# A change to a kernel

A Trainium2 kernel in raw Bass. Each change is traced through the code before it is run; then its result is given, and at the end why.

## The inputs

From the reference program:

~~~python
kernel_name = 'mk_sandwich_d1_jaxref_r8_5a1ea3'
~~~

The reference program's inputs, by name, type and shape:

~~~text
L0_attn_x: float32 [8, 512, 128]
L0_attn_ln_gamma: float32 [128]
L0_attn_ln_beta: float32 [128]
L0_attn_w_qkv: float32 [128, 3072]
L0_attn_w_out: float32 [1024, 128]
L0_ffn_centroids: float32 [8, 128]
L0_ffn_ln_g: float32 [8, 128]
L0_ffn_ln_b: float32 [8, 128]
L0_ffn_w1: float32 [8, 512, 128]
L0_ffn_b1: float32 [8, 512]
L0_ffn_w2: float32 [8, 128, 512]
L0_ffn_b2: float32 [8, 128]
~~~

## The kernel

This version passes the check below. Parts that the changes do not touch are left out, as marked.

~~~python
from contextlib import ExitStack
import numpy as np
import concourse.bass as bass
from concourse import mybir
F32 = mybir.dt.float32
F32R = mybir.dt.float32r
I32 = mybir.dt.int32
U32 = mybir.dt.uint32
ALU = mybir.AluOpType
ACT = mybir.ActivationFunctionType
AX = mybir.AxisListType
B, N, D = 8, 512, 128
H, DH = 16, 64
E, F = 8, 512
P = 128
EPS = 1e-5
SCALE = DH ** -0.5
NP = H // 2
PAIRS = B * NP
KT = N // P
TILES = B * KT
HALF = DH // 2
WC = 2 * P
FC = F // P
LEAD = 3
FIRST_PAIR = -4
# ... lines 27 to 64 stand in the diff
    if n < 0:
        return early.get(n, ())
    return (n + 8,) if n + 8 < PAIRS else ()
def v_made(n):
    return sum(len(v_groups(i)) for i in range(FIRST_PAIR, n))
def clamp(v, top):
    return max(0, min(v, top))
def extra(n):
    b, q = n // NP, n % NP
    if q == 4 and 1 <= b + 2 < B:
        return "x", b + 2
    if q == 0 and 0 <= b - 2 < B:
        return "rank", b - 2
    kind = {3: "o", 6: "xs", 7: "aff"}.get(q)
    return (kind, b - 1) if kind and 0 <= b - 1 < B else None
def max_of(s):
# ... lines 81 to 87 stand in the diff
    with ctx:
        def sem(name):
            return ctx.enter_context(nc.semaphore(name))
        def keep(name, shape, dt=F32):
            return ctx.enter_context(nc.sbuf_tensor(name, shape, dt))
        ident = keep("ident", [P, P])
        ones = keep("ones", [P, P])
        upper = keep("upper", [P, P])
        ones_r = keep("ones_r", [P, P], F32R)
        gbs = keep("gbs", [P, 2])
        minus_half = keep("minus_half", [P, 8])
# ... lines 99 to 118 stand in the diff
        neg_mean = keep("neg_mean", [P, KT])
        var_in = keep("var_in", [P, 2, KT])
        rs = keep("rs", [P, 2, KT])
        nb = keep("nb", [P, 2, KT])
        pst6 = keep("pst6", [P, KT, 6])
        pmv = keep("pmv", [P, KT, 2])
# ... lines 125 to 131 left out
        ra = keep("ra", [P, KT, E])
        rb = keep("rb", [P, KT, E])
        rk = keep("rk", [P, KT + 1, E])
        first = keep("first", [P, KT])
        ohz = keep("ohz", [P, 2 * KT + 1, E])
        oh = ohz[:, KT:2 * KT, :]
        posf = keep("posf", [P, KT])
        pos = keep("pos", [P, KT], U32)
        vals = keep("vals", [P, 2, KT, H * DH])
        late = vals[:, 0, :, :].rearrange("p k n -> p (k n)")
# ... lines 142 to 149 stand in the diff
        wqk_all = at("wqk_all", [P, 2, NP * WC], F32R)
        probs = at("probs", [P, 2, KT, 2, N])
        psums = at("psums", [P, 2, 2, N])
        qk = at("qk", [P, 2, 2, N])
        qk_hi = at("qk_hi", [P, 3, 2, N], F32R)
        qk_lo = at("qk_lo", [P, 2, 2, N], F32R)
        rope_c = at("rope_c", [P, 2, 2, N])
        rope_s = at("rope_s", [P, 2, N])
        rope_w = at("rope_w", [P, 2, N])
        xt = at("xt", [P, N])
        xt_hi = at("xt_hi", [P, 2, N], F32R)
        xt_lo = at("xt_lo", [P, 2, N], F32R)
        xraw = at("xraw", [P, 2, KT, D])
        xn = at("xn", [P, KT, D])
        wv_all = at("wv_all", [P, 2, H * DH], F32R)
        wo_all = at("wo_all", [P, NP, D])
        cs = at("cs", [P, 2, N])
        mxp = at("mxp", [P, 2, KT, P])
        negm = at("negm", [P, 2, N], F32R)
        osb = at("osb", [P, 3, N])
        den_sb = at("den_sb", [P, N])
# ... lines 171 to 173 left out
        rden = at("rden", [P, N])
        onorm = at("onorm", [P, N])
        ot = at("ot", [P, N])
        asb = at("asb", [P, KT, D])
        tm = at("tm", [P, KT, D])
        xq = at("xq", [P, KT, D])
        xst = at("xst", [P, N])
        w_land = probs[:, 0, :, :, :].rearrange("p k h n -> p (k h n)")[:, 0:NP * WC]
# ... lines 182 to 186 left out
        w2s = ff("w2s", [P, E, FC, D])
        rows_in = ff("rows_in", [P, NR, ROW])
        xte = ff("xte", [P, NB, P])
        hcol = ff("hcol", [P, NB, FC, P])
        yrow = ff("yrow", [P, NB, D])
        ores = ff("ores", [P, NB, D])
        fst = ff("fst", [P, NB, 8])
        frs = ff("frs", [P, NB, 2])
        ffn.close()
        bank = [ctx.enter_context(nc.psum_tensor(f"bank{i}", [P, 512], F32)) for i in range(4)]
        st_ps = ctx.enter_context(nc.psum_tensor("st_ps", [P, 2, N], F32))
        mx_ps = ctx.enter_context(nc.psum_tensor("mx_ps", [P, 2, N], F32))
        scr0, scr1, o_ps, out_ps = bank
        h_ps = (mx_ps, st_ps)
        z_ps = o_ps[:, 0:D]
# ... lines 202 to 264 left out
        aff_mm = sem("aff_mm")
        aff_read = sem("aff_read")
        q_mx = sem("q_mx")
        q_ea = sem("q_ea")
        q_oh = sem("q_oh")
# ... lines 270 to 281 stand in the diff
        f_t = sem("f_t")
        f_xte = sem("f_xte")
        f_h = sem("f_h")
        f_r0 = sem("f_r0")
        f_r1 = sem("f_r1")
        f_z = sem("f_z")
# ... lines 288 to 294 stand in the diff
        f_out = [sem(f"f_out{w}") for w in range(NB)]
        def ge(eng, s, v):
            if v is None or isinstance(v, int) and v <= 0:
                return
            eng.wait_ge(s, v)
        def halves(h):
# ... lines 301 to 307 stand in the diff
        x_b = x.rearrange("b (t p) d -> b p t d", p=P)
        out_rows = out.rearrange("b n d -> (b n) d")
        block = ctx.enter_context(nc.Block())
        @block.sync
        def _(sp):
# ... lines 313 to 329 left out
            def rden_in_(m):
                ge(sp, o_norm, m)
                sp.wait_ge(rden_out, 16 * (m + 1))
                for h in range(2):
                    sp.dma_start(rden[halves(h), :], rden_row[h:h + 1, :].to_broadcast([DH, N])).then_inc(rden_in, 16)
# ... lines 335 to 342 left out
            for c in range(4):
                sp.dma_start(w_land[:, c * N:(c + 1) * N], wqk[:, c * N:(c + 1) * N]).then_inc(s_wqk[c], 16)
                if c == 0:
                    sp.dma_start(cs[:, :, :], rope.rearrange("c p n -> p c n")).then_inc(s_const, 16)
            sp.dma_start(wv_land, wv).then_inc(s_wv, 16)
            load_x(1)
# ... lines 349 to 374 stand in the diff
                sp.dma_start(w1st[:, t % NW, :], w1x[bass.ds(e, 1)].rearrange("o p c -> p (o c)")).then_inc(f_w1[t % NW], 16)
            for n in range(FIRST_PAIR, LAST_PAIR):
                b, q = n // NP, n % NP
                m = n - 2
                if q == 1 and 0 <= n and b + 2 < B:
                    load_x(b + 2)
                if q == 2 and 1 <= b <= B:
# ... lines 382 to 392 left out
                if n == 57:
                    sp.wait_ge(av_done, 7 * NP)
                    sp.dma_start(b2s[:, :, :], b2.rearrange("(o e) d -> o e d", o=1).to_broadcast([P, E, D])).then_inc(s_ew, 16)
# ... lines 396 to 401 left out
            for t in range(sum(len(loads_at(n)) for n in range(FIRST_PAIR, LAST_PAIR)), SLOTS):
                load_slot(t)
            for t in range(SLOTS - NB, SLOTS):
                sent(sp, t)
        @block.gpsimd
        def _(pool):
            g = nc.gpsimd
            order = [0]
            def link(ins):
                order[0] += 1
                ins.then_inc(s_gc, 1)
                pool.wait_ge(s_gc, order[0])
            g.memset(ident[:, :], 0.0)
            g.memset(upper[:, :], 1.0)
            g.memset(minus_half[:, :], -0.5)
            g.memset(eps[:, :], EPS)
            link(g.memset(ones[:, :], 1.0))
            g.affine_select(out=ident[:, :], in_=ident[:, :], compare_op=ALU.not_equal, fill=1.0,
                            base=0, pattern=[[-1, P]], channel_multiplier=1).then_inc(s_gconst, 1)
            def rstd_x(b):
                pool.wait_ge(p_v, 2 * KT * (b + 1))
                ge(pool, p_xn, KT * b)
                g.tensor_scalar(pneg[:, :], pmv[:, :, 0], -1.0, None, ALU.mult)
                g.tensor_scalar(pvar[:, :], pmv[:, :, 1], 1.0 + EPS, EPS * EPS, ALU.mult, ALU.add).then_inc(p_g, 1)
                pool.wait_ge(p_g, 2 * b + 1)
                g.tensor_tensor(prs[:, :], pvar[:, :], minus_half[:, 0:KT], ALU.pow).then_inc(p_g, 1)
                pool.wait_ge(p_g, 2 * b + 2)
                g.tensor_tensor(pnb[:, :], pneg[:, :], prs[:, :], ALU.mult).then_inc(p_rstd, 1)
            rstd_x(0)
            g.affine_select(out=upper[:, :], in_=upper[:, :], compare_op=ALU.is_gt, fill=0.0,
                            base=0, pattern=[[1, P]], channel_multiplier=-1)
            def iota(ap, step, cm=0, base_=0):
                return g.iota(ap, [[step, ap.shape[-1]]], base=base_, channel_multiplier=cm,
                              allow_small_or_imprecise_dtypes=True)
            g.memset(pay[:, :, :], 0.0)
            g.memset(fill[:, :], 0.0).then_inc(r_p, 1)
# ... lines 438 to 446 stand in the diff
            iota(part[:, :], 1, cm=1).then_inc(s_gconst, 1)
            def low_x(b):
                pool.wait_ge(p_hi, b + 1)
                g.tensor_tensor(xt_lo[:, b % 2, :], xt[:, :], xt_hi[:, b % 2, :].bitcast(F32), ALU.subtract).then_inc(p_lo, 1)
            def low_weights(c):
                pool.wait_ge(s_whi, c + 1)
                cols = slice(c * N, (c + 1) * N)
                g.tensor_tensor(wqk_all[:, 1, cols], w_land[:, cols], wqk_all[:, 0, cols].bitcast(F32),
                                ALU.subtract).then_inc(s_wlo, 1)
            def low_wv(c):
                pool.wait_ge(s_vhi, c + 1)
                cols = slice(c * N, (c + 1) * N)
                g.tensor_tensor(wv_all[:, 1, cols], wv_land[:, cols], wv_all[:, 0, cols].bitcast(F32),
                                ALU.subtract).then_inc(s_vlo, 1)
# ... lines 461 to 467 left out
            def add_rope(j):
                pool.wait_ge(swap_in, 64 * (j + 1))
                ge(pool, lo_done, j - 1)
                g.tensor_tensor(qk[:, j % 2, :, :], rope_c[:, j % 2, :, :], rope_w[:, :, :], ALU.add).then_inc(rope_added, 1)
            def add_probs(n, half):
                ge(pool, den_mm, n)
                pool.wait_ge(exp_done, 4 * n + 2 * half + 2)
                g.tensor_tensor(psums[:, half, :, :], probs[:, n % 2, 2 * half, :, :], probs[:, n % 2, 2 * half + 1, :, :],
                                ALU.add).then_inc(pool_sum, 1)
            def normalise(m):
# ... lines 478 to 480 left out
                g.tensor_tensor(onorm[:, :], osb[:, m % 3, :], rden[:, :], ALU.mult).then_inc(o_norm, 1)
            def rstd_a(b):
                pool.wait_ge(q_v, 4 * KT * b + 2 * KT)
                g.tensor_scalar(neg_mean[:, :], mv[:, :, 0], -1.0, None, ALU.mult)
                g.tensor_scalar(var_in[:, 0, :], mv[:, :, 1], EPS, None, ALU.add).then_inc(q_g, 1)
                pool.wait_ge(q_g, 4 * b + 1)
                g.tensor_tensor(rs[:, 0, :], var_in[:, 0, :], minus_half[:, 0:KT], ALU.pow).then_inc(q_g, 1)
                pool.wait_ge(q_g, 4 * b + 2)
                g.tensor_tensor(nb[:, 0, :], neg_mean[:, :], rs[:, 0, :], ALU.mult).then_inc(a_rstd, 1)
            def add_x1(b):
# ... lines 491 to 493 left out
                g.tensor_tensor(pay[:, :, X1:X1 + D], xq[:, :, :], tm[:, :, :], ALU.add).then_inc(x1_done, 1)
            def rstd_s(b):
                pool.wait_ge(q_v, 4 * KT * b + 4 * KT)
                both = neg_mean[:, :].rearrange("p (o t) -> p o t", o=1).to_broadcast([P, 2, KT])
                g.tensor_scalar(neg_mean[:, :], mv[:, :, 0], -1.0, None, ALU.mult)
                g.tensor_scalar(var_in[:, 0, :], mv[:, :, 1], EPS, None, ALU.add)
                g.tensor_scalar(var_in[:, 1, :], mv[:, :, 1], 1.0 + EPS, EPS * EPS, ALU.mult, ALU.add).then_inc(q_g, 1)
                pool.wait_ge(q_g, 4 * b + 3)
                g.tensor_tensor(rs[:, :, :], var_in[:, :, :], minus_half[:, :].rearrange("p (o t) -> p o t", o=2), ALU.pow)\
                 .then_inc(q_g, 1)
                pool.wait_ge(q_g, 4 * b + 4)
                g.tensor_tensor(nb[:, :, :], both, rs[:, :, :], ALU.mult).then_inc(x_rstd, 1)
            def scatter(b):
# ... lines 507 to 521 stand in the diff
                    g.tensor_tensor(ores[:, before, :], yrow[:, before, :], rows_in[:, (t - 1) % NR, X1:X1 + D], ALU.add)\
                     .then_inc(f_res, 1)
                    pool.wait_ge(f_res, t)
                    g.indirect_dma_start(out=out_rows,
                                         out_offset=bass.IndirectOffsetOnAxis(
                                             ap=rows_in[:, (t - 1) % NR, TOKEN:TOKEN + 1].bitcast(U32), axis=0),
                                         in_=ores[:, before, :], in_offset=None, bounds_check=B * N - 1,
                                         oob_is_err=False).then_inc(f_out[before], 16)
            for n in range(FIRST_PAIR, LAST_PAIR):
                b, q = n // NP, n % NP
# ... lines 532 to 535 left out
                if q == 3 and 0 <= b and b + 2 < B:
                    rstd_x(b + 2)
                if q == 4 and 0 <= b - 1 < B:
                    rstd_a(b - 1)
                if q == 5 and 0 <= b + 2 < B and b + 2 >= 1:
                    low_x(b + 2)
                if 0 <= n < PAIRS:
                    add_probs(n, 0)
                if q == 1 and 0 <= b - 2 < B:
                    scatter(b - 2)
                if q == 5 and 0 <= b - 1 < B:
                    rstd_s(b - 1)
                if 0 <= n + LEAD < PAIRS:
# ... lines 549 to 560 stand in the diff
                step(t)
        @block.scalar
        def _(act):
            a = nc.scalar
            def high_weights(c):
                act.wait_ge(s_wqk[c], 16)
                cols = slice(c * N, (c + 1) * N)
                a.activation(wqk_all[:, 0, cols], w_land[:, cols], ACT.Copy).then_inc(s_whi, 1)
            def high_wv(c):
                act.wait_ge(s_wv, 16)
                cols = slice(c * N, (c + 1) * N)
                a.activation(wv_all[:, 0, cols], wv_land[:, cols], ACT.Copy).then_inc(s_vhi, 1)
            def norm_x(b):
                act.wait_ge(p_rstd, b + 1)
                ge(act, p_tr, b)
                for t in range(KT):
                    a.activation(xn[:, t, :], xraw[:, b % 2, t, :], ACT.Identity, bias=pnb[:, t:t + 1],
                                 scale=prs[:, t:t + 1]).then_inc(p_xn, 1)
            def turn_x(b):
# ... lines 580 to 583 left out
                a.activation(xt[:, :], scr1[:, :], ACT.Identity, bias=gbs[:, 1:2], scale=gbs[:, 0:1]).then_inc(p_xt, 1)
            def high_x(b):
                act.wait_ge(p_xt, b + 1)
                ge(act, qk_proj, 2 * NP * (b - 1))
                ge(act, v_proj, NP * (b - 1))
                a.activation(xt_hi[:, b % 2, :], xt[:, :], ACT.Copy).then_inc(p_hi, 1)
            def copy_v(G):
                act.wait_ge(v_proj, G + 1)
                b, half, t = G // 8, G % 8 // KT, G % KT
                ge(act, av_done, NP * (b - 1))
                a.activation(vals[:, b % 2, t, half * N:(half + 1) * N], scr0[:, :], ACT.Copy).then_inc(v_read, 1)
# ... lines 595 to 617 left out
            def copy_out(b):
                act.wait_ge(out_mm, NP * (b + 1))
                ge(act, o_tr, b)
                a.activation(ot[:, :], out_ps[:, :], ACT.Copy).then_inc(ot_done, 1)
            def copy_a(b):
                act.wait_ge(o_tr, b + 1)
                a.activation(asb[:, :, :], scr1[:, :].rearrange("p (t d) -> p t d", d=D), ACT.Copy).then_inc(a_copied, 1)
            def norm_a(b):
# ... lines 626 to 628 left out
                for t in range(KT):
                    a.activation(tm[:, t, :], asb[:, t, :], ACT.Identity, bias=nb[:, 0, t:t + 1],
                                 scale=rs[:, 0, t:t + 1]).then_inc(tm_done, 1)
            def norm_s(b):
                act.wait_ge(x_rstd, b + 1)
                for t in range(KT):
                    a.activation(pay[:, t, XS:XS + D], pay[:, t, X1:X1 + D], ACT.Identity, bias=nb[:, 0, t:t + 1],
                                 scale=rs[:, 0, t:t + 1]).then_inc(xs_done, 1)
            def norm_h(b):
                for t in range(KT):
                    a.activation(pay[:, t, XH:XH + D], pay[:, t, X1:X1 + D], ACT.Identity, bias=nb[:, 1, t:t + 1],
# ... lines 640 to 646 left out
                a.activation(ea[:, :], am[:, :], ACT.Exp, scale=-1.0).then_inc(q_ea, 1)
            def step(t):
                if 0 <= t + 2 < SLOTS:
                    u, w = (t + 2) % NB, (t + 2) % NW
                    act.wait_ge(f_t, t + 3)
                    act.wait_ge(f_w1[w], 16 * ((t + 2) // NW + 1))
# ... lines 653 to 663 stand in the diff
            high_weights(0)
            norm_x(0)
            act.wait_ge(s_gconst, 1)
            a.activation(ones_r[:, :], ones[:, :], ACT.Copy).then_inc(s_onesr, 1)
            turn_x(0)
            high_x(0)
            high_wv(0)
# ... lines 671 to 674 left out
            for n in range(FIRST_PAIR, LAST_PAIR):
                b, q = n // NP, n % NP
# ... lines 677 to 679 left out
                if q == 5 and 1 <= b + 2 < B:
# ... lines 681 to 688 left out
                if q == 3 and 0 <= b - 1 < B:
                    copy_out(b - 1)
                if q == 6 and 0 <= b - 1 < B:
                    norm_s(b - 1)
                if q == 0 and 0 <= b - 2 < B:
# ... lines 694 to 700 left out
                if q == 4 and 0 <= b - 1 < B:
                    norm_a(b - 1)
                if q == 6 and 0 <= b - 1 < B:
# ... lines 704 to 706 left out
                if q == 6 and 0 <= b - 1 < B:
                    copy_xs(b - 1)
                if q == 3 and 0 <= b - 1 < B:
                    copy_a(b - 1)
                if q == 4 and 1 <= b + 2 < B:
                    turn_x(b + 2)
                if q == 3 and 0 <= b and b + 2 < B:
# ... lines 714 to 719 left out
        def _(dve):
            v = nc.vector
            steps = [0]
            def link(ins):
                steps[0] += 1
                ins.then_inc(r_v, 1)
                dve.wait_ge(r_v, steps[0])
            def stats_of(tiles_, six, two, own, done):
                for t in range(KT):
                    v.bn_stats(six[:, t, :], tiles_[t]).then_inc(own, 1)
                dve.wait_ge(own, done + KT)
                for t in range(KT):
                    v.bn_aggr(two[:, t, :], six[:, t, :]).then_inc(own, 1)
# ... lines 733 to 740 left out
            def stats_s(b):
                dve.wait_ge(x1_done, b + 1)
                stats_of([pay[:, t, X1:X1 + D] for t in range(KT)], st6, mv, q_v, 4 * KT * b + 2 * KT)
            def rope_products(j, t):
# ... lines 745 to 748 left out
                v.tensor_tensor(rope_s[:, t, :], ps[:, :], cs[:, 1, :], ALU.mult).then_inc(rope_read, 1)
                v.tensor_tensor(rope_c[:, j % 2, t, :], ps[:, :], cs[:, 0, :], ALU.mult).then_inc(rope_read, 1)
            def low_qk(j):
                dve.wait_ge(hi_done, j + 1)
                ge(dve, st_mm, 4 * (j - 1))
                v.tensor_tensor(qk_lo[:, j % 2, :, :], qk[:, j % 2, :, :], qk_hi[:, j % 3, :, :].bitcast(F32),
                                ALU.subtract).then_inc(lo_done, 1)
            def maxima(j, qt):
# ... lines 757 to 759 left out
                v.tensor_reduce(mxp[:, j % 2, qt, 0:P:DH], mx_ps[:, :, :], AX.X, ALU.max).then_inc(max_read, 1)
            def recip(m):
                dve.wait_ge(den8_in, 16 * (m + 1))
                ge(dve, rden_out, 16 * m)
                v.tensor_reduce(dsum[:, :], den8[:, :, :].rearrange("p a c -> p c a"), AX.X, ALU.add).then_inc(den_added, 1)
                dve.wait_ge(den_added, m + 1)
                v.reciprocal(rden8[:, :], dsum[:, :]).then_inc(den_recip, 1)
            def over(ap, n):
                return ap.rearrange("p (e o) -> p e o", o=1).to_broadcast([P, ap.shape[-1], n])
            def under(ap, n):
                return ap.rearrange("p (o e) -> p o e", o=1).to_broadcast([P, n, ap.shape[-1]])
            def choose(b):
# ... lines 772 to 774 left out
                v.tensor_reduce(am[:, :], af[:, :, :], AX.X, ALU.max).then_inc(q_mx, 1)
                dve.wait_ge(q_mx, b + 1)
                link(v.tensor_tensor(ra[:, :, :], af[:, :, :], over(am[:, :], E), ALU.is_lt))
                link(v.scalar_tensor_tensor(out=rb[:, :, :], in0=ra[:, :, :], scalar=float(2 * E),
                                            in1=under(iota8[:, :], KT), op0=ALU.mult, op1=ALU.add))
                link(v.tensor_reduce(first[:, :], rb[:, :, :], AX.X, ALU.min))
                v.tensor_tensor(oh[:, :, :], under(iota8[:, :], KT), over(first[:, :], E), ALU.is_equal).then_inc(q_oh, 1)
# ... lines 782 to 817 stand in the diff
                    link(v.tensor_tensor(a0, a0, a1, ALU.mult))
                    link(v.tensor_tensor(a1, a0, under(iota8[:, :], count), ALU.mult))
# ... lines 820 to 854 stand in the diff
            stats_x(1)
            dve.wait_ge(s_const, 32)
            dve.wait_ge(s_gconst, 2)
            v.tensor_tensor(tri[:, :, :], over(iota8[:, :], E), under(iota8[:, :], E), ALU.is_ge)
            for n in range(FIRST_PAIR, LAST_PAIR):
                b, q = n // NP, n % NP
                for kt in range(KT):
# ... lines 862 to 870 left out
                    if kt == 2 and q == 2 and 0 <= b and b + 2 < B:
                        stats_x(b + 2)
                    if kt == 1 and q == 4 and 0 <= b - 1 < B:
                        stats_a(b - 1)
                    if kt == 1 and q == 5 and 0 <= b - 1 < B:
                        stats_s(b - 1)
                    if kt == 3 and q == 7 and 0 <= b - 1 < B:
                        choose(b - 1)
                    if kt == 3 and q == 0 and 0 <= b - 2 < B:
# ... lines 880 to 887 left out
        def _(pe):
            t_ = nc.tensor
            def extra_read(n):
                last = next((extra(i) for i in range(n - 1, FIRST_PAIR - 1, -1) if extra(i)), None)
                if last:
                    kind, b = last
                    s = {"x": p_xt, "o": a_copied, "xs": xst_done, "aff": aff_read, "rank": rank_read}[kind]
# ... lines 895 to 897 left out
            def turn_x(b):
                pe.wait_ge(p_xn, KT * (b + 1))
                for t in range(KT):
                    ins = t_.transpose(scr1[:, t * P:(t + 1) * P], xn[:, t, :], ident[:, :])
                ins.then_inc(p_tr, 1)
            def project(ps, j, kind):
                b, c0 = j // NP, j % NP * WC + kind * P
                hi, lo = wqk_all[:, 0, c0:c0 + P], wqk_all[:, 1, c0:c0 + P]
                t_.matmul(ps[:, :], lo, xt_hi[:, b % 2, :], start=True, stop=False)
                t_.matmul(ps[:, :], hi, xt_lo[:, b % 2, :], start=False, stop=False)
                t_.matmul(ps[:, :], hi, xt_hi[:, b % 2, :], start=False, stop=True).then_inc(qk_proj, 1)
            def project_q(n):
                j = n + LEAD
                pe.wait_ge(p_lo, j // NP + 1)
                pe.wait_ge(s_wlo, j % NP // 2 + 1)
# ... lines 913 to 921 left out
            def project_v(n, G):
# ... lines 923 to 927 left out
                toks, cols = slice(t * P, (t + 1) * P), slice(half * N, (half + 1) * N)
                t_.matmul(scr0[:, :], xt_hi[:, b % 2, toks], wv_all[:, 1, cols], start=True, stop=False)
                t_.matmul(scr0[:, :], xt_lo[:, b % 2, toks], wv_all[:, 0, cols], start=False, stop=False)
                t_.matmul(scr0[:, :], xt_hi[:, b % 2, toks], wv_all[:, 0, cols], start=False, stop=True).then_inc(v_proj, 1)
            def max_scores(j, qt):
                pe.wait_ge(hi_done, j + 1)
                ge(pe, max_read, 4 * j + qt)
                for h in range(2):
                    ins = t_.matmul(mx_ps[:, h, :], qk_hi[halves(h), j % 3, 0, qt * P:(qt + 1) * P], qk_hi[halves(h), j % 3, 1, :],
                                    start=True, stop=True)
                ins.then_inc(max_mm, 1)
            def turn_max(n):
# ... lines 940 to 945 left out
                for k in range(KT):
                    ins = t_.transpose(scr1[:, k * P:(k + 1) * P], mxp[:, j % 2, k, :], ident[:, :])
                ins.then_inc(t_done, 1)
            def scores(n, kt):
# ... lines 950 to 955 left out
                for h in range(2):
                    t_.matmul(st_ps[:, h, :], lo[halves(h), 1, ks], hi[halves(h), 0, :], start=True, stop=False)
                for h in range(2):
                    t_.matmul(st_ps[:, h, :], hi[halves(h), 1, ks], lo[halves(h), 0, :], start=False, stop=False)
                for h in range(2):
                    t_.matmul(st_ps[:, h, :], hi[halves(h), 1, ks], hi[halves(h), 0, :], start=False, stop=False)
                for h in range(2):
                    ins = t_.matmul(st_ps[:, h, :], ones_r[halves(h), :], negm[halves(h), n % 2, :], start=False, stop=True)
                ins.then_inc(st_mm, 1)
            def weigh(n, kt):
                b, p = n // NP, n % NP
# ... lines 967 to 970 left out
                for h in range(2):
                    c0 = (2 * p + h) * DH
                    ins = t_.matmul(o_ps[halves(h), :], vals[:, b % 2, kt, c0:c0 + DH], probs[:, n % 2, kt, h, :],
                                    start=(kt == 0), stop=(kt == KT - 1))
                if kt == KT - 1:
                    ins.then_inc(av_done, 1)
            def denominators(n):
# ... lines 978 to 982 left out
                for a in range(2):
                    for h in range(2):
                        c0 = (2 * a + h) * HALF
                        ins = t_.matmul(scr1[c0:c0 + HALF, :], ones[:, 0:HALF], psums[:, a, h, :], start=True, stop=True,
                                        tile_position=(0, c0))
                ins.then_inc(den_mm, 1)
            def project_out(m):
                b, p = m // NP, m % NP
# ... lines 991 to 993 left out
                t_.matmul(out_ps[:, :], wo_all[:, p, :], onorm[:, :], start=(p == 0), stop=(p == NP - 1)).then_inc(out_mm, 1)
            def turn_out(b):
                pe.wait_ge(ot_done, b + 1)
                for t in range(KT):
                    ins = t_.transpose(scr1[:, t * P:(t + 1) * P], ot[:, t * P:(t + 1) * P], ident[:, :])
                ins.then_inc(o_tr, 1)
            def turn_xs(b):
                pe.wait_ge(xs_done, KT * (b + 1))
                for t in range(KT):
                    ins = t_.transpose(scr1[:, t * P:(t + 1) * P], pay[:, t, XS:XS + D], ident[:, :])
                ins.then_inc(xs_tr, 1)
            def affinities(b):
                pe.wait_ge(xst_done, b + 1)
                for t in range(KT):
                    ins = t_.matmul(scr1[:, t * E:(t + 1) * E], xst[:, t * P:(t + 1) * P], cts[:, :], start=True, stop=True)
                ins.then_inc(aff_mm, 1)
            def ranks(b):
                pe.wait_ge(q_oh, b + 1)
                flat = ohz[:, :, :].rearrange("p t e -> p (t e)")
                for d in range(KT + 1):
                    ins = t_.matmul(scr1[:, 0:(KT + 1) * E], (ones if d else upper)[:, :], flat[:, (KT - d) * E:(2 * KT + 1 - d) * E],
                                    start=(d == 0), stop=(d == KT))
                ins.then_inc(rank_mm, 1)
            def step(t):
                if 0 <= t + 2 < SLOTS:
                    at_ = (t + 2) % NR
                    pe.wait_ge(f_rows[at_], 16 * ((t + 2) // NR + 1))
# ... lines 1021 to 1023 left out
                    t_.transpose(scr0[:, 0:P], rows_in[:, at_, XH:XH + D], ident[:, :]).then_inc(f_t, 1)
                if 0 <= t + 1 < SLOTS:
                    u, w = (t + 1) % NB, (t + 1) % NW
                    pe.wait_ge(f_xte, t + 2)
                    ge(pe, f_r0, t)
                    ge(pe, f_r1, t)
                    if t + 1 == 0:
# ... lines 1031 to 1037 stand in the diff
                    u = t % NB
                    e = pe.value_load(texp[0:1, t:t + 1], min_val=0, max_val=E - 1)
                    pe.wait_ge(f_r0, t + 1)
                    pe.wait_ge(f_r1, t + 1)
                    ge(pe, f_u, t)
                    if t == 0:
                        pe.wait_ge(o_copied, PAIRS)
                        pe.wait_ge(s_ew, 16 * 9)
                    for c in range(FC):
                        t_.matmul(z_ps, hcol[:, u, c, :], w2s[:, bass.ds(e, 1), c, :].rearrange("p o d -> p (o d)"),
                                  start=(c == 0), stop=False)
                    t_.matmul(z_ps, ident[:, :], b2s[:, bass.ds(e, 1), :].rearrange("p o d -> p (o d)"),
                              start=False, stop=True).then_inc(f_z, 1)
# ... lines 1051 to 1055 left out
            for n in range(FIRST_PAIR, LAST_PAIR):
                for kt in range(KT):
# ... lines 1058 to 1073 left out
                    if kt == 3 and extra(n):
                        kind, b = extra(n)
# ... lines 1076 to 1079 left out
                        if kind == "x":
                            turn_x(b)
                        if kind == "o":
                            turn_out(b)
                        if kind == "xs":
                            turn_xs(b)
                        if kind == "aff":
                            affinities(b)
                        if kind == "rank":
# ... lines 1089 to 1099 left out
def rope_constants():
    inv_freq = (1.0 / 10000.0 ** (np.arange(0, DH, 2, dtype=np.float32) / np.float32(DH))).astype(np.float32)
    at = np.maximum(np.arange(N) - 1, 0).astype(np.float32)
    angle = at[None, :] * inv_freq[:, None]
    cos, sin = np.cos(angle), np.sin(angle)
    tables = np.zeros((2, P, N), np.float32)
# ... lines 1106 to 1108 left out
def kernel(L0_attn_x, L0_attn_ln_gamma, L0_attn_ln_beta, L0_attn_w_qkv, L0_attn_w_out, L0_ffn_centroids,
# ... lines 1110 to 1112 left out
    w = np.asarray(L0_attn_w_qkv).reshape(D, 3, NP, 2, DH)
    parts = (np.asarray(L0_ffn_w1).transpose(0, 2, 1), np.asarray(L0_ffn_b1).reshape(E, FC, P).transpose(0, 2, 1),
             np.asarray(L0_ffn_ln_g).reshape(E, D, 1), np.asarray(L0_ffn_ln_b).reshape(E, D, 1))
    w1x = np.concatenate(parts, axis=2)
    arrays = {
        "x": np.asarray(L0_attn_x),
        "wqk": w[:, 0:2].transpose(0, 2, 1, 3, 4).reshape(D, NP * WC),
        "wv": w[:, 2].reshape(D, H * DH),
        "wo": np.asarray(L0_attn_w_out).reshape(NP, 2 * DH, D).transpose(1, 0, 2).reshape(2 * DH, NP * D),
        "rope": rope_constants(),
        "gb": np.stack([np.asarray(L0_attn_ln_gamma), np.asarray(L0_attn_ln_beta)], axis=1),
# ... lines 1124 to 1130 left out
    args = [nc.dram_tensor(k, a.shape, mybir.dt.from_np(a.dtype), kind="ExternalInput").ap() for k, a in arrays.items()]
# ... lines 1132 to 1134 left out
~~~

## The check

Each version is built for the chip and then run in the instruction-level simulator with its race detector on. The run must end, and the outputs must be finite and agree with the reference within bounds. A version can fail by a data race, a semaphore race, a deadlock, NaN or inf, wrong values, a read of memory that it has not written, or a refusal by the build. The simulator fills memory that was never written with NaN and refuses most reads of bytes that still belong to an earlier tile. The race detector takes semaphore waits and drains, with what follows from them, as order. Queue order serves between TensorE's matmuls and transposes, except in the row-tile case below; on another engine it does not order a compute instruction's write after an earlier compute instruction's read, whatever the distance. It also counts as data races, when nothing orders them, two engines on one PSUM bank and 32-partition quadrant, reads included; two matmuls from different row tiles of one tiling mode into one bank and quadrant; and two Pool instructions in which different Q7 cores both read or both write the same 16 partitions, the cores being counted from each operand's start partition. A wait on an engine's compute instruction covers its earlier compute instructions. Most reads of SBUF or PSUM bytes last written under another tensor's name are refused, padding included.

## Change 1, to the kernel above

~~~diff
--- before.py
+++ after.py
@@ -27,38 +27,31 @@
 LAST_PAIR = PAIRS + 11
 XH, XS, X1, ALPHA, TOKEN, ROW = 0, D, 2 * D, 3 * D, 3 * D + 1, 3 * D + 4
 NO_TOKEN = 1 << 20
-ROUNDS = ((0, B),)
-R_SLOTS = [(b1 - b0) * KT + E - 1 for b0, b1 in ROUNDS]
-R_CAP = [(b1 - b0) * N + P for b0, b1 in ROUNDS]
-R_FIRST = [sum(R_SLOTS[:r]) for r in range(len(ROUNDS))]
-SLOTS = sum(R_SLOTS)
+ROUNDS = ((B, TILES + E - 1),)
+SLOTS = TILES + E - 1
+R_FIRST = [0] + [upto for b1, upto in ROUNDS[:-1]]
+R_COUNT = [upto - first for first, (b1, upto) in zip(R_FIRST, ROUNDS)]
+CAP = B * N + P
+DUMMY = E * CAP
 W1C = F + FC + 2
 NR, NW, NB = 8, 4, 4
-def round_of(b):
-    return next(r for r, (b0, b1) in enumerate(ROUNDS) if b0 <= b < b1)
 def round_of_slot(t):
     return max(r for r in range(len(ROUNDS)) if R_FIRST[r] <= t)
+PER = 2
 def steps_at(n):
     if len(ROUNDS) == 1 or n < PAIRS:
         return range(0)
     top = R_FIRST[-1] - 2
-    return range(-2, 0) if n == PAIRS else range(min(3 * (n - PAIRS - 1), top), min(3 * (n - PAIRS), top))
+    return range(min(PER * (n - PAIRS) - 2, top), min(PER * (n - PAIRS + 1) - 2, top))
 def steps_after():
     done = [t for n in range(PAIRS, LAST_PAIR) for t in steps_at(n)]
     return range(done[-1] + 1 if done else -2, SLOTS + 1)
 def table_at(n, kt):
-    for r, (b0, b1) in enumerate(ROUNDS):
+    for r, (b1, upto) in enumerate(ROUNDS):
         if b1 < B and kt == 3 and b1 * NP + 10 <= n < b1 * NP + 14:
             return r, n - b1 * NP - 10
         if b1 == B and n in (PAIRS + 9, PAIRS + 10) and kt % 2 == 0:
             return r, 2 * (n - PAIRS - 9) + kt // 2
-    return None
-def fills_at(n):
-    for r, (b0, b1) in enumerate(ROUNDS):
-        first = b1 * NP + (11 if b1 < B else 9)
-        each = 2 if b1 < B else 4
-        if first <= n < first + E // each:
-            return r, range(each * (n - first), each * (n - first + 1))
     return None
 def v_groups(n):
     early = {-3: (0, 1), -2: (2, 3, 4), -1: (5, 6, 7)}
@@ -81,7 +74,7 @@
     j, qt = (s + 7) // KT, (s + 7) % KT
     return (j, qt) if 0 <= j < PAIRS else None
 def sandwich_program(nc, x, wqk, wv, wo, rope, gb, cent_t, w1x, w2t, b2, out):
-    rows = [nc.dram_tensor(f"rows{r}", (E * cap + P, ROW), F32, kind="Internal").ap() for r, cap in enumerate(R_CAP)]
+    rows = nc.dram_tensor("rows", (DUMMY + P, ROW), F32, kind="Internal").ap()
     den_row = nc.dram_tensor("den_row", (4, N), F32, kind="Internal").ap()
     rden_row = nc.dram_tensor("rden_row", (2, N), F32, kind="Internal").ap()
     ctx = ExitStack()
@@ -99,20 +92,21 @@
         eps = keep("eps", [P, 1])
         cts = keep("cts", [P, E])
         pay = keep("pay", [P, KT, ROW])
-        base = keep("base", [P, len(ROUNDS), E])
+        base = keep("base", [P, E])
+        taken = keep("taken", [P, E])
+        filled = keep("filled", [P, E], I32)
         token = keep("token", [P, TILES])
         iota8 = keep("iota8", [P, E])
-        first_row = keep("first_row", [P, len(ROUNDS), E])
+        first_row = keep("first_row", [P, E])
         iota128 = keep("iota128", [P, TILES])
-        iotas = keep("iotas", [P, max(R_SLOTS)])
+        iotas = keep("iotas", [P, max(R_COUNT)])
         tri = keep("tri", [P, E, E])
         em = keep("em", [P, E, E])
-        ex = keep("ex", [P, 5, E])
-        sl = keep("sl", [P, 3, max(R_SLOTS)])
+        ex = keep("ex", [P, 8, E])
+        sl = keep("sl", [P, 3, max(R_COUNT)])
         texp = keep("texp", [P, SLOTS], I32)
         tdest = keep("tdest", [P, SLOTS], I32)
         fill = keep("fill", [P, ROW])
-        fpos = keep("fpos", [P, len(ROUNDS), E], U32)
         part = keep("part", [P, 1])
         st6 = keep("st6", [P, KT, 6])
         mv = keep("mv", [P, KT, 2])
@@ -142,8 +136,8 @@
         w1st = late[:, 0:NW * W1C].rearrange("p (w c) -> p w c", c=W1C)
         b2s = late[:, NW * W1C:NW * W1C + E * D].rearrange("p (e d) -> p e d", d=D)
         cmp = late[:, NW * W1C + E * D:NW * W1C + E * D + E * TILES].rearrange("p (e t) -> p e t", t=TILES)
-        sa0 = late[:, 3400:3400 + max(R_SLOTS) * E].rearrange("p (s e) -> p s e", e=E)
-        sa1 = late[:, 3720:3720 + max(R_SLOTS) * E].rearrange("p (s e) -> p s e", e=E)
+        sa0 = late[:, 3400:3400 + max(R_COUNT) * E].rearrange("p (s e) -> p s e", e=E)
+        sa1 = late[:, 3720:3720 + max(R_COUNT) * E].rearrange("p (s e) -> p s e", e=E)
         attn = ExitStack()
         def at(name, shape, dt=F32):
             return attn.enter_context(nc.sbuf_tensor(name, shape, dt))
@@ -270,12 +264,12 @@
         rank_mm = sem("rank_mm")
         rank_read = sem("rank_read")
         q_route = sem("q_route")
-        q_scat = [sem(f"q_scat{r}") for r in range(len(ROUNDS))]
-        s_fpos = sem("s_fpos")
+        q_scat = sem("q_scat")
+        s_filled = sem("s_filled")
         s_route = sem("s_route")
         r_v = sem("r_v")
         r_p = sem("r_p")
-        s_fill = [sem(f"s_fill{r}") for r in range(len(ROUNDS))]
+        s_fill = sem("s_fill")
         s_dummy = sem("s_dummy")
         f_rows = [sem(f"f_rows{w}") for w in range(NR)]
         f_w1 = [sem(f"f_w1{w}") for w in range(NW)]
@@ -288,7 +282,7 @@
         f_u = sem("f_u")
         f_bn = sem("f_bn")
         f_stat = sem("f_stat")
-        f_g = sem("f_g")
+        f_sq = sem("f_sq")
         f_rstd = sem("f_rstd")
         f_norm = sem("f_norm")
         f_res = sem("f_res")
@@ -301,7 +295,7 @@
             return slice(h * DH, (h + 1) * DH)
         def scattered(eng, b):
             if b >= 0:
-                eng.wait_ge(q_scat[round_of(b)], 16 * KT * (b + 1 - ROUNDS[round_of(b)][0]))
+                eng.wait_ge(q_scat, 16 * KT * (b + 1))
         def sent(eng, t):
             if t >= 0:
                 eng.wait_ge(f_out[t % NB], 16 * (t // NB + 1))
@@ -349,26 +343,31 @@
             sp.dma_start(wo_all[:, :, :], wo.rearrange("q (p d) -> q p d", d=D)).then_inc(s_wo, 16)
             sp.dma_start(cts[:, :], cent_t).then_inc(s_cts, 16)
             sp.wait_ge(r_p, 2)
-            for r in range(len(ROUNDS)):
-                sp.dma_start(rows[r][E * R_CAP[r]:E * R_CAP[r] + P, :], fill[:, :]).then_inc(s_dummy, 16)
+            sp.dma_start(rows[DUMMY:DUMMY + P, :], fill[:, :]).then_inc(s_dummy, 16)
             def loads_at(n):
                 if len(ROUNDS) == 1 or n < PAIRS - 1:
                     return range(0)
                 top = R_FIRST[-1]
-                return range(0, 2) if n == PAIRS - 1 else range(min(2 + 3 * (n - PAIRS), top), min(5 + 3 * (n - PAIRS), top))
+                first = 2 + PER * (n - PAIRS)
+                return range(0, 2) if n == PAIRS - 1 else range(min(first, top), min(first + PER, top))
             def load_slot(t):
                 r = round_of_slot(t)
                 if t == R_FIRST[r]:
-                    b0, b1 = ROUNDS[r]
+                    b1, upto = ROUNDS[r]
+                    if b1 == B:
+                        sp.wait_ge(s_filled, 1)
+                        for e in range(E):
+                            end = sp.value_load(filled[0:1, e:e + 1], min_val=0, max_val=DUMMY - P)
+                            sp.dma_start(rows[bass.ds(end, P), :], fill[:, :]).then_inc(s_fill, 16)
+                        sp.wait_ge(s_fill, 16 * E)
                     sp.wait_ge(s_route, r + 1)
-                    sp.wait_ge(q_scat[r], 16 * KT * (b1 - b0))
-                    sp.wait_ge(s_fill[r], 16 * E)
-                    sp.wait_ge(s_dummy, 16 * len(ROUNDS))
+                    sp.wait_ge(q_scat, 16 * KT * b1)
+                    sp.wait_ge(s_dummy, 16)
                     sp.wait_ge(av_done, PAIRS - 1)
                     sp.wait_ge(pool_sum, 2 * (PAIRS - 1))
-                at_row = sp.value_load(tdest[0:1, t:t + 1], min_val=0, max_val=E * R_CAP[r])
+                at_row = sp.value_load(tdest[0:1, t:t + 1], min_val=0, max_val=DUMMY)
                 sent(sp, t - NR)
-                sp.dma_start(rows_in[:, t % NR, :], rows[r][bass.ds(at_row, P), :]).then_inc(f_rows[t % NR], 16)
+                sp.dma_start(rows_in[:, t % NR, :], rows[bass.ds(at_row, P), :]).then_inc(f_rows[t % NR], 16)
                 e = sp.value_load(texp[0:1, t:t + 1], min_val=0, max_val=E - 1)
                 ge(sp, f_r0, t - NW + 1)
                 ge(sp, f_r1, t - NW + 1)
@@ -438,9 +437,9 @@
             pool.wait_ge(r_p, 1)
             g.memset(fill[:, TOKEN:TOKEN + 1].bitcast(U32), NO_TOKEN).then_inc(r_p, 1)
             iota(iota8[:, :], 1)
-            for r, cap in enumerate(R_CAP):
-                iota(first_row[:, r, :], cap)
-                iota(base[:, r, :], cap)
+            g.memset(taken[:, :], 0.0)
+            iota(first_row[:, :], CAP)
+            iota(base[:, :], CAP)
             iota(iota128[:, :], P)
             iota(iotas[:, :], 1)
             iota(token[:, :], P, cm=1)
@@ -507,15 +506,10 @@
                 pool.wait_ge(q_route, b + 1)
                 pool.wait_ge(xh_done, KT * (b + 1))
                 for t in range(KT):
-                    g.indirect_dma_start(out=rows[round_of(b)], out_offset=bass.IndirectOffsetOnAxis(ap=pos[:, t:t + 1], axis=0),
-                                         in_=pay[:, t, :], in_offset=None).then_inc(q_scat[round_of(b)], 16)
+                    g.indirect_dma_start(out=rows, out_offset=bass.IndirectOffsetOnAxis(ap=pos[:, t:t + 1], axis=0),
+                                         in_=pay[:, t, :], in_offset=None).then_inc(q_scat, 16)
             def step(t):
-                w, before = t % NB, (t - 1) % NB
-                if 0 <= t < SLOTS:
-                    pool.wait_ge(f_stat, t + 1)
-                    g.tensor_tensor(frs[:, w, 0:1], fst[:, w, 7:8], eps[:, :], ALU.add).then_inc(f_g, 1)
-                    pool.wait_ge(f_g, t + 1)
-                    g.tensor_tensor(frs[:, w, 0:1], frs[:, w, 0:1], minus_half[:, 0:1], ALU.pow).then_inc(f_rstd, 1)
+                before = (t - 1) % NB
                 if 0 <= t - 1:
                     pool.wait_ge(f_norm, t)
                     sent(pool, t - 1 - NB)
@@ -549,12 +543,6 @@
                     add_rope(n + LEAD)
                 if q == 4 and 0 <= b - 1 < B:
                     add_x1(b - 1)
-                if fills_at(n):
-                    r, experts = fills_at(n)
-                    pool.wait_ge(s_fpos, r + 1)
-                    for e in experts:
-                        g.indirect_dma_start(out=rows[r], out_offset=bass.IndirectOffsetOnAxis(ap=fpos[:, r, e:e + 1], axis=0),
-                                             in_=fill[:, :], in_offset=None).then_inc(s_fill[r], 16)
                 for t in steps_at(n):
                     step(t)
             for t in steps_after():
@@ -653,11 +641,15 @@
                     ge(act, f_h, t + 3 - NB)
                     a.activation(xte[:, u, :], scr0[:, 0:P], ACT.Identity, bias=w1st[:, w, F + FC + 1:F + FC + 2],
                                  scale=w1st[:, w, F + FC:F + FC + 1]).then_inc(f_xte, 1)
+                if 0 <= t - 1:
+                    w = (t - 1) % NB
+                    act.wait_ge(f_stat, t)
+                    a.activation(frs[:, w, 0:1], fst[:, w, 7:8], ACT.Sqrt, bias=eps[:, :]).then_inc(f_sq, 1)
                 if 0 <= t + 1 < SLOTS:
                     u, w = (t + 1) % NB, (t + 1) % NW
                     act.wait_ge(f_h, t + 2)
                     ge(act, f_z, t + 2 - NB)
-                    for c in range(2):
+                    for c in range(3):
                         ins = a.activation(hcol[:, u, c, :], h_ps[(t + 1) % 2][:, 0, c * P:(c + 1) * P], ACT.Relu,
                                            bias=w1st[:, w, F + c:F + c + 1])
                     ins.then_inc(f_r0, 1)
@@ -782,36 +774,44 @@
             def place(b):
                 dve.wait_ge(q_ea, b + 1)
                 scattered(dve, b - 1)
-                of = base[:, round_of(b), :]
                 link(v.tensor_scalar(posf[:, :], ea[:, :], 1.0, None, ALU.add))
                 link(v.reciprocal(pay[:, :, ALPHA], posf[:, :]))
                 v.tensor_copy(pay[:, :, TOKEN].bitcast(U32), token[:, KT * b:KT * b + KT])
                 dve.wait_ge(rank_mm, b + 1)
                 v.tensor_copy(rk[:, :, :], scr1[:, 0:(KT + 1) * E].rearrange("p (t e) -> p t e", e=E)).then_inc(rank_read, 1)
                 dve.wait_ge(rank_read, b + 1)
-                link(v.tensor_tensor(ra[:, :, :], rk[:, 0:KT, :], under(of, KT), ALU.add))
-                v.tensor_tensor(of, of, rk[:, KT, :], ALU.add)
+                link(v.tensor_tensor(ra[:, :, :], rk[:, 0:KT, :], under(base[:, :], KT), ALU.add))
+                v.tensor_tensor(base[:, :], base[:, :], rk[:, KT, :], ALU.add)
                 link(v.tensor_tensor(rb[:, :, :], ra[:, :, :], oh[:, :, :], ALU.mult))
                 link(v.tensor_reduce(first[:, :], rb[:, :, :], AX.X, ALU.add))
                 v.tensor_copy(pos[:, :], first[:, :]).then_inc(q_route, 1)
             def table(r, part_):
-                b0, b1 = ROUNDS[r]
-                count, dummy, tiles_ = R_SLOTS[r], float(E * R_CAP[r]), KT * (b1 - b0)
+                b1, upto = ROUNDS[r]
+                last, count, tiles_ = b1 == B, R_COUNT[r], KT * b1
                 a0, a1, numbers = sa0[:, 0:count, :], sa1[:, 0:count, :], iotas[:, 0:count]
                 columns = slice(R_FIRST[r], R_FIRST[r] + count)
                 if part_ == 0:
                     dve.wait_ge(q_route, b1)
                     dve.wait_ge(av_done, 7 * NP)
-                    v.tensor_scalar(fpos[:, r, :], base[:, r, :], part[:, 0:1], None, ALU.add).then_inc(s_fpos, 1)
-                    link(v.tensor_tensor(ex[:, 0, :], base[:, r, :], first_row[:, r, :], ALU.subtract))
+                    if last:
+                        v.tensor_copy(filled[:, :], base[:, :]).then_inc(s_filled, 1)
+                    link(v.scalar_tensor_tensor(out=ex[:, 0, :], in0=base[:, :], scalar=0.0 if last else 1.0 - P,
+                                                in1=first_row[:, :], op0=ALU.add, op1=ALU.subtract))
                     link(v.tensor_tensor(cmp[:, :, 0:tiles_], over(ex[:, 0, :], tiles_), under(iota128[:, 0:tiles_], E), ALU.is_gt))
-                    link(v.tensor_reduce(ex[:, 1, :], cmp[:, :, 0:tiles_], AX.X, ALU.add))
+                    link(v.tensor_reduce(ex[:, 5, :], cmp[:, :, 0:tiles_], AX.X, ALU.add))
+                    link(v.tensor_tensor(ex[:, 1, :], ex[:, 5, :], taken[:, :], ALU.subtract))
                 if part_ == 1:
                     link(v.tensor_tensor(em[:, :, :], under(ex[:, 1, :], E), tri[:, :, :], ALU.mult))
                     link(v.tensor_reduce(ex[:, 2, :], em[:, :, :], AX.X, ALU.add))
                     link(v.tensor_tensor(ex[:, 3, :], ex[:, 2, :], ex[:, 1, :], ALU.subtract))
-                    link(v.scalar_tensor_tensor(out=ex[:, 4, :], in0=ex[:, 3, :], scalar=-float(P), in1=first_row[:, r, :],
+                    link(v.tensor_tensor(ex[:, 6, :], taken[:, :], ex[:, 3, :], ALU.subtract))
+                    link(v.scalar_tensor_tensor(out=ex[:, 4, :], in0=ex[:, 6, :], scalar=float(P), in1=first_row[:, :],
                                                 op0=ALU.mult, op1=ALU.add))
+                    if not last:
+                        link(v.scalar_tensor_tensor(out=ex[:, 7, :], in0=ex[:, 2, :], scalar=float(count), in1=taken[:, :],
+                                                    op0=ALU.min, op1=ALU.add))
+                        link(v.tensor_scalar(ex[:, 6, :], ex[:, 3, :], float(count), None, ALU.min))
+                        link(v.tensor_tensor(taken[:, :], ex[:, 7, :], ex[:, 6, :], ALU.subtract))
                 if part_ == 2:
                     link(v.tensor_tensor(a0, under(ex[:, 2, :], count), over(numbers, E), ALU.is_gt))
                     link(v.tensor_tensor(a1, under(ex[:, 3, :], count), over(numbers, E), ALU.is_le))
@@ -820,35 +820,36 @@
                     link(v.tensor_reduce(sl[:, 0, 0:count], a1, AX.X, ALU.add))
                     v.tensor_copy(texp[:, columns], sl[:, 0, 0:count])
                 if part_ == 3:
-                    link(v.tensor_scalar(sl[:, 1, 0:count], numbers, float(P), -dummy, ALU.mult, ALU.add))
+                    link(v.tensor_scalar(sl[:, 1, 0:count], numbers, float(P), -float(DUMMY), ALU.mult, ALU.add))
                     link(v.tensor_tensor(a1, under(ex[:, 4, :], count), over(sl[:, 1, 0:count], E), ALU.add))
                     link(v.tensor_tensor(a1, a0, a1, ALU.mult))
                     link(v.tensor_reduce(sl[:, 2, 0:count], a1, AX.X, ALU.add))
-                    v.tensor_scalar(tdest[:, columns], sl[:, 2, 0:count], dummy, None, ALU.add).then_inc(s_route, 1)
+                    v.tensor_scalar(tdest[:, columns], sl[:, 2, 0:count], float(DUMMY), None, ALU.add).then_inc(s_route, 1)
             def step(t):
-                w, before = t % NB, (t - 1) % NB
+                if 0 <= t - 1:
+                    w = (t - 1) % NB
+                    here = rows_in[:, (t - 1) % NR, :]
+                    dve.wait_ge(f_z, t)
+                    ge(dve, f_res, t - NB)
+                    v.scalar_tensor_tensor(out=yrow[:, w, :], in0=z_ps, scalar=here[:, ALPHA:ALPHA + 1], in1=here[:, XS:XS + D],
+                                           op0=ALU.mult, op1=ALU.add).then_inc(f_u, 1)
+                    dve.wait_ge(f_u, t)
+                    v.bn_stats(fst[:, w, 0:6], yrow[:, w, :]).then_inc(f_bn, 1)
+                    dve.wait_ge(f_bn, t)
+                    v.bn_aggr(fst[:, w, 6:8], fst[:, w, 0:6]).then_inc(f_stat, 1)
                 if 0 <= t + 1 < SLOTS:
                     u = (t + 1) % NB
                     dve.wait_ge(f_h, t + 2)
                     ge(dve, f_z, t + 2 - NB)
-                    for c in range(2, FC):
-                        ins = v.tensor_scalar(hcol[:, u, c, :], h_ps[(t + 1) % 2][:, 1, (c - 2) * P:(c - 1) * P],
-                                              w1st[:, (t + 1) % NW, F + c:F + c + 1], 0.0, ALU.add, ALU.max)
-                    ins.then_inc(f_r1, 1)
+                    v.tensor_scalar(hcol[:, u, 3, :], h_ps[(t + 1) % 2][:, 1, 0:P], w1st[:, (t + 1) % NW, F + 3:F + 4], 0.0,
+                                    ALU.add, ALU.max).then_inc(f_r1, 1)
                 if 0 <= t - 1:
+                    w = (t - 1) % NB
+                    dve.wait_ge(f_sq, t)
+                    v.reciprocal(frs[:, w, 1:2], frs[:, w, 0:1]).then_inc(f_rstd, 1)
                     dve.wait_ge(f_rstd, t)
-                    v.tensor_scalar(yrow[:, before, :], yrow[:, before, :], fst[:, before, 6:7], frs[:, before, 0:1],
+                    v.tensor_scalar(yrow[:, w, :], yrow[:, w, :], fst[:, w, 6:7], frs[:, w, 1:2],
                                     ALU.subtract, ALU.mult).then_inc(f_norm, 1)
-                if 0 <= t < SLOTS:
-                    here = rows_in[:, t % NR, :]
-                    dve.wait_ge(f_z, t + 1)
-                    ge(dve, f_res, t + 1 - NB)
-                    v.scalar_tensor_tensor(out=yrow[:, w, :], in0=z_ps, scalar=here[:, ALPHA:ALPHA + 1], in1=here[:, XS:XS + D],
-                                           op0=ALU.mult, op1=ALU.add).then_inc(f_u, 1)
-                    dve.wait_ge(f_u, t + 1)
-                    v.bn_stats(fst[:, w, 0:6], yrow[:, w, :]).then_inc(f_bn, 1)
-                    dve.wait_ge(f_bn, t + 1)
-                    v.bn_aggr(fst[:, w, 6:8], fst[:, w, 0:6]).then_inc(f_stat, 1)
             stats_x(0)
             v.memset(mxp[:, :, :, :], 0.0)
             v.memset(ohz[:, :, :], 0.0)
@@ -1031,7 +1032,7 @@
                         pe.wait_ge(max_read, KT * PAIRS)
                         pe.wait_ge(exp_done, KT * PAIRS)
                     for c in range(FC):
-                        ins = t_.matmul(h_ps[(t + 1) % 2][:, c // 2, c % 2 * P:(c % 2 + 1) * P], w1st[:, w, c * P:(c + 1) * P],
+                        ins = t_.matmul(h_ps[(t + 1) % 2][:, c // 3, c % 3 * P:(c % 3 + 1) * P], w1st[:, w, c * P:(c + 1) * P],
                                         xte[:, u, :], start=True, stop=True)
                     ins.then_inc(f_h, 1)
                 if 0 <= t < SLOTS:
~~~

### Trace

1. Hunks in order.
- Constants: one round, `ROUNDS = ((B, TILES + E - 1),)`, with `CAP`, `DUMMY`, `R_COUNT`, `PER`; `round_of` and `fills_at` go.
- DRAM: a single `rows`. SBUF: `base` and `first_row` become [P, E]; `taken`, `filled` are new; `ex` has 8 rows; `fpos` goes; `sa0`/`sa1` are sized by `R_COUNT`.
- Semaphores: `q_scat`, `s_fill` become single, `s_filled` replaces `s_fpos`, `f_sq` replaces `f_g`.
- SP: the dummy write, and eight dynamic fill DMAs inside `load_slot`.
- Pool: memset of `taken`; `step` loses its rstd half; the indirect fills go.
- ACT: `Sqrt` of slot t-1; relu on three chunks.
- DVE: `place`, `table`, and a reordered `step`.
- PE: `h_ps` indexing by `c // 3`, `c % 3`.

2. Sizes. TILES = 32, so SLOTS = 39 and R_FIRST = [0], R_COUNT = [39]. CAP = 4096 + 128 = 4224; DUMMY = 33792; `rows` has 33920 rows. `sa0` covers 3400..3712, below 3720; `sa1` covers 3720..4032, below the 4096 of `late`. `cmp` ends at 4*518 + 1024 + 256 = 3352, below 3400. SBUF growth is about 130 bytes a partition, too little to sum.

3. Does the fill address stay in bounds? `filled` copies `base`, which is e*4224 plus the expert's count. The largest is 7*4224 + 4096 = 33664 = DUMMY - P, exactly `max_val`. For any e the fill ends by e*4224 + 4224, the next expert's first row, so no foreign row is overwritten.

4. Is `filled` ready? `v.tensor_copy(filled...)` increments `s_filled`; SP has `sp.wait_ge(s_filled, 1)` before `value_load`. The last `base` update in `place(7)` is followed by `link(...)` on `rb`, whose wait covers the earlier DVE instruction. No later write to `base` exists. `fill` is ordered by `sp.wait_ge(r_p, 2)`.

5. Can SP block its own progress? With one round `loads_at` returns `range(0)`, so `load_slot(0)` runs after SP's loop. Its wait needs DVE's table at n = 73 (`table_at`: PAIRS + 9, kt 0). Nothing SP issues after slot 0 is needed for that, since the `b2s` load comes at n = 57. No cycle.

6. Do the fills race with `scatter(7)`? Pool issues that scatter at n = 73 and SP fills after `s_filled`, before waiting on `q_scat`; the two are unordered. The bytes differ: scatters of expert e write below its final `base`, fills start at it. In the version that passes, the indirect fills after `s_fpos` were likewise unordered against `scatter(7)`. That pattern was accepted with disjoint rows. The slot loads come after `sp.wait_ge(s_fill, 16 * E)`, 128 for eight DMAs, and `q_scat` at 512 = 8 batches * 4 * 16. Both are full totals, so the Trainium skill's DMA page, where only the full count means landed, is satisfied.

7. Table values. `taken` is zeroed by Pool before `iota(part...)`'s `s_gconst`; DVE has `dve.wait_ge(s_gconst, 2)`. `last` is true, so ex0 = base + 0 - first_row = count; ex5 counts tiles; ex1 = ex5 - 0. In part 1, ex2 and ex3 are the inclusive and exclusive sums; ex6 = -ex3; ex4 = -128*ex3 + first_row, the old formula. ex7 is skipped and never read. Each step is a `link`. Part 3 uses the old dummy value, 8*4224 = 33792.

8. PSUM layout. PE places chunks 0,1,2 at bank half 0, columns 0..383, and chunk 3 at half 1, columns 0..127. ACT reads `[.., 0, c*P..]` for c = 0..2; DVE reads `[.., 1, 0:P]` into `hcol[:, u, 3, :]`. All four chunks are covered, with one reader per bank. PE reuses the pair for slot t+1 after `f_r0`, `f_r1` ≥ t, when slot t-1 has been read by both. Each chunk is a complete start/stop group, so clearing the bank's bits loses no sum; data stays, as the skill's PSUM page states.

9. Does the reordered step loop deadlock? At t = -2, -1, PE makes `f_t`, `f_h`; ACT and DVE fill hcol for slot 0 at t = -1. At t = 0 PE computes z(0): `f_r0`, `f_r1` ≥ 1 are met. At t = 1 DVE waits `f_z` ≥ 1, produces `f_u` = 1, `f_stat` = 1; ACT's sqrt waits `f_stat` ≥ 1, gives `f_sq` = 1; DVE then takes the reciprocal. PE's z(1) needs `f_u` ≥ 1 and hcol(1) from t = 0. In general z(t) needs ACT and DVE of step t-1 and y(t-1) of DVE step t, which needs z(t-1). ACT's xte precedes its sqrt, and of ACT's steps h(t+1) needs none later than step t-1. At t = 39 slot 38 finishes: `f_z`, `f_sq`, `f_norm` all reach 39. No cycle is printed.

10. Buffer reuse, slot t-1 over slot t-5. `ge(dve, f_res, t - NB)` at t = 5 waits 1: Pool has read yrow of slot 0, after `f_norm`, so DVE's own reads of `fst[6:7]` and `frs[1:2]` are closed through Pool. ACT's old read of `fst[7:8]` is closed by `dve.wait_ge(f_sq, ...)`. ACT rewriting `frs[0:1]` waits `f_stat` ≥ 5, a DVE instruction after reciprocal 0, which it covers.

11. Same-slot DVE dependencies. yrow to bn_stats by `f_u`; to bn_aggr by `f_bn`; mean to norm by `f_sq`, which followed `f_stat`; reciprocal to norm by `f_rstd`. The skill's Vector page warns that queue order does not make a read-after-write safe; every such pair has a wait.

12. Removed waits on Pool: `f_stat` and `f_g`. Pool's remaining reads of yrow and `rows_in` hang on `f_norm` ≥ t, whose chain runs through `f_z` and PE's `f_rows`. `rows_in` is reloaded only after `sent(sp, t - NR)`. hcol reuse is guarded by `f_z` ≥ t+2-NB on both engines, `w1st` by both `f_r0` and `f_r1`.

13. New ACT operand `eps[:, :]`: written by an early Pool memset and covered by `act.wait_ge(s_gconst, 1)`. `frs` lies in former attention bytes and now has ACT as first writer. Its chain, `f_stat` back through `f_z`, the loads, `s_route` and `q_route` = 8, follows batch 7's whole attention, which needs all pairs' sums. Sqrt then reciprocal gives 1/sqrt(var + eps), finite also for zero-filled rows.

14. Weighing. No fault was found. The riskiest new access is the SP write `rows[bass.ds(end, P), :]` beside pending scatters; it is closed by disjoint rows from `filled` = `base`, and for its readers by `sp.wait_ge(s_fill, 16 * E)`. Left-out lines that might still use a removed name cannot be judged. The forecast is a pass.

Verdict before the run: it passes the check (chance of passing: 83 in 100).

### Result

The version passed the check.

## Why change 1 passed

A near version failed with a data race:

~~~text
PsumBankConflict: PSUM bank conflict (core 0): Activation READ(mx_ps) and the earlier DVE READ(mx_ps) both use PSUM bank 7, partitions 0-31, and nothing orders them: the earlier instruction is DVE instruction #1041 and engine Activation is only synchronized with DVE instructions through #1040.
[cut]
~~~

From that version to this one:

~~~diff
--- before.py
+++ after.py
@@ -651,5 +651,5 @@
                     ge(act, f_z, t + 2 - NB)
                     for c in range(3):
-                        ins = a.activation(hcol[:, u, c, :], h_ps[(t + 1) % 2][:, c // 2, c % 2 * P:(c % 2 + 1) * P], ACT.Relu,
+                        ins = a.activation(hcol[:, u, c, :], h_ps[(t + 1) % 2][:, 0, c * P:(c + 1) * P], ACT.Relu,
                                            bias=w1st[:, w, F + c:F + c + 1])
                     ins.then_inc(f_r0, 1)
@@ -842,5 +842,5 @@
                     dve.wait_ge(f_h, t + 2)
                     ge(dve, f_z, t + 2 - NB)
-                    v.tensor_scalar(hcol[:, u, 3, :], h_ps[(t + 1) % 2][:, 1, P:2 * P], w1st[:, (t + 1) % NW, F + 3:F + 4], 0.0,
+                    v.tensor_scalar(hcol[:, u, 3, :], h_ps[(t + 1) % 2][:, 1, 0:P], w1st[:, (t + 1) % NW, F + 3:F + 4], 0.0,
                                     ALU.add, ALU.max).then_inc(f_r1, 1)
                 if 0 <= t - 1:
@@ -1033,5 +1033,5 @@
                         pe.wait_ge(exp_done, KT * PAIRS)
                     for c in range(FC):
-                        ins = t_.matmul(h_ps[(t + 1) % 2][:, c // 2, c % 2 * P:(c % 2 + 1) * P], w1st[:, w, c * P:(c + 1) * P],
+                        ins = t_.matmul(h_ps[(t + 1) % 2][:, c // 3, c % 3 * P:(c % 3 + 1) * P], w1st[:, w, c * P:(c + 1) * P],
                                         xte[:, u, :], start=True, stop=True)
                     ins.then_inc(f_h, 1)
~~~

The easiest place to break is the FFN bias-and-ReLU, because the change moves one chunk from DVE to ACT, making a 3:1 split of what each slot's four matmuls leave in `h_ps`. Both engines start on the same `f_h` and nothing orders one against the other, so they must never share a PSUM bank. PE writes `h_ps[(t + 1) % 2][:, c // 3, c % 3 * P:(c % 3 + 1) * P]`: chunks 0 to 2 fill columns 0 to 383 of half 0, chunk 3 columns 0 to 127 of half 1. ACT reads only `[:, 0, c * P:(c + 1) * P]`, DVE only `[:, 1, 0:P]`.

The near version kept `c // 2`. Chunk 2 then lay in half 1, columns 0 to 127, for ACT, beside chunk 3 in columns 128 to 255 for DVE. Half 1 of `mx_ps` is bank 7, the bank in the message, with an Activation read and a DVE read that nothing orders. Disjoint columns do not help: the rule, in the message, the stated check and the Trainium skill's PSUM page, goes by bank and 32-partition quadrant, and counts two reads.

The kernel before this change also used `c // 2`, but its ACT loop was `for c in range(2)` and DVE took `range(2, FC)`, so each half had one reader. PE's reuse of a pair is held by the waits on both `f_r0` and `f_r1`.

On a chip. No chip run of this version is shown, and a pass in the simulator leaves that open.

The trace in hindsight. The forecast was right. Step 8 decided it: it placed chunks 0, 1, 2 in half 0 and chunk 3 in half 1, with "one reader per bank", which is what the near version lacked. Step 12's list of removed Pool waits leaves out `s_fpos`, which step 6 treats. Step 14 named the SP fill write as the riskiest access, while the near run shows the bank split to be the tighter place. The pass settles, for the simulator, the fills beside `scatter(7)` and the step order of step 9. Step 13's "former attention bytes" rests on left-out lines.

To carry over. When work on a PSUM tile is re-split between ACT and DVE, recompute the bank of every chunk and check that each bank and quadrant has one reader or a wait between the two; disjoint columns and read-only access do not suffice.
